# A change to a kernel

A Trainium2 kernel in raw Bass. Each change is traced through the code before it is run; then its result is given, and at the end why.

## The inputs

From the reference program:

~~~python
kernel_name = 'mk_seq_postln_d1_jaxref_r8_2b4ec6'
~~~

The reference program's inputs, by name, type and shape:

~~~text
L0_attn_hidden_states: float32 [8, 1024, 128]
L0_attn_q_w: float32 [1024, 128]
L0_attn_k_w: float32 [256, 128]
L0_attn_v_w: float32 [256, 128]
L0_attn_o_w: float32 [128, 1024]
L0_attn_dw_r: float32 [128, 1, 7]
L0_attn_pw_r: float32 [128, 128]
L0_attn_dw_i: float32 [128, 1, 7]
L0_attn_pw_i: float32 [128, 128]
L0_attn_gate_w: float32 [128, 128]
L0_attn_alpha_raw: float32 [1]
L0_ffn_centroid: float32 [8, 128]
L0_ffn_Wg: float32 [8, 128, 342]
L0_ffn_bg: float32 [8, 342]
L0_ffn_W1: float32 [8, 128, 342]
L0_ffn_b1: float32 [8, 342]
L0_ffn_W2: float32 [8, 342, 128]
L0_ffn_b2: float32 [8, 128]
~~~

## The kernel

This version passes the check below. Parts that the changes do not touch are left out, as marked.

~~~python
from contextlib import ExitStack
import numpy as np
import concourse.bass as bass
from concourse import mybir
P = 128
B, SEQ, D = 8, 1024, 128
C = 64
NC = SEQ // C
FR, FI = C // 2 + 1, C // 2
LOW = 4
HR, HI = FR - LOW, FI - LOW
KS = 7
# ... lines 13 to 15 left out
NT = B * TB
LT = NC * LOW
E, HF, TOPK = 8, 342, 2
# ... lines 19 to 21 left out
ROW = 144
RD = D + E
UNITS = TOPK * NT + NPAIR - 1
ITER = (UNITS + 1) // 2
SETTLE = ITER - NT
UPAD = 2 * ITER
WE = 4 * HF
NORMS = 3
GATS = 4
CT = 16
NCH = NT // CT
EARLY = NCH - 1
BLK = 4
PB = NPAIR // BLK
BR = PB * CT
NF = 16
TQ = 4
# ... lines 39 to 55 left out
def constants():
# ... lines 57 to 65 left out
    high = np.zeros((P, P))
# ... lines 67 to 95 left out
def resident_constants():
# ... lines 97 to 124 left out
    same, earlier = r[:, None] // CT == r[None, :] // CT, r[:, None] % CT < r[None, :] % CT
# ... lines 126 to 135 left out
    parts["unit"] = halves(np.tile(np.arange(UPAD) + 1.0, (P, 1)))
# ... lines 137 to 147 left out
def program(nc, x, qw, kw, vw, ow, dwr, pwr, dwi, pwi, gw, alpha, cent, Wg, bg, W1, b1, W2, b2, cst1, cst2, out):
# ... lines 149 to 153 left out
    ctx = ExitStack()
    with ctx:
        def sb(name, shape, dt=F32):
            return ctx.enter_context(nc.sbuf_tensor(name, shape, dt))
        ps = ctx.enter_context(nc.psum_tensor("ps", [P, 8, 512], F32))
# ... lines 159 to 161 left out
        def short(name, rows=P):
            return con(name, rows).bitcast(BF16)
        ident = con("ident")
        wts = sb("wts", [P, E, WE], F32R)
        w2s = sb("w2s", [HG + 1, E, 3 * D])
# ... lines 167 to 171 left out
        idx = sb("idx", [P, NT], U32)
        steptab = sb("steptab", [1, ITER, 10], I32)
        maskT = sb("maskT", [P, E + 3, NT], BF16)
        OH = sb("OH", [P, NCH, NPAIR, CT], BF16)
        s1, s2, df, ew, dn, w1, w2 = (sb("r_" + k, [P, NT]) for k in ("s1", "s2", "df", "ew", "dn", "w1", "w2"))
        zb = sb("zb", [P, P], BF16)
# ... lines 178 to 183 stand in the diff
def phase1(nc, g):
    ps, cr, ident, wts = (g[k] for k in ("ps", "cr", "ident", "wts"))
    lg, sq, cn, rows_t, x_t, c1 = (g[k] for k in ("lg", "sq", "cn", "rows_t", "x_t", "c1"))
    rows_out, rest_in, bias_out, w_early, xt, yl, nl = (g[k] for k in ("rows_out", "rest_in", "bias_out", "w_early", "xt", "yl", "nl"))
    ctx = ExitStack()
    with ctx:
        def sb(name, shape, dt=F32):
            return ctx.enter_context(nc.sbuf_tensor(name, shape, dt))
        def sem(name):
            return ctx.enter_context(nc.semaphore(name))
# ... lines 194 to 200 left out
        owT = sb("owT", [P, NKV, 2, D])
        pwT = sb("pwT", [P, 3, D])
# ... lines 203 to 209 left out
        xres = sb("xres", [P, TB, D])
        x1s = sb("x1s", [P, TB, D])
# ... lines 212 to 251 left out
        parts = nc.dram_tensor("bias_parts", (2, E, 2 * HF), F32).ap()
# ... lines 253 to 285 left out
        def _(sp):
            sp.dma_start(xt[:, :, :], x_t[0]).then_inc(s["x_in"], 16)
# ... lines 288 to 295 left out
            def step(t, X, Y, T):
                if X:
                    if Y:
                        sp.wait_ge(s["dft_done"], 2 * t)
                        sp.dma_start(xt[:, :, :], x_t[bass.ds(t, 1), :, :, :].rearrange("b p j d -> p (b j) d")).then_inc(s["x_in"], 16)
# ... lines 301 to 311 left out
                if X and not Y:
                    sp.dma_start(cr[:, g["c2"]["gblk"][0]:], g["cst2"][:, g["c2"]["gblk"][0]:]).then_inc(rest_in, 16)
                    sp.dma_start(braw[:, 0:HF], g["bg"]).then_inc(s["bias_in"], 16)
                    sp.dma_start(braw[:, HF:], g["b1"]).then_inc(s["bias_in"], 16)
                if T:
                    sp.wait_ge(s["x1_done"], TB * (t - 1))
                    sp.dma_start(rows_t[bass.ds(t - 2, 1), :, :, 0:D].rearrange("b p j d -> p (b j) d"), x1s[:, :, :]).then_inc(rows_out, 16)
# ... lines 319 to 322 left out
            def tail():
                sp.wait_ge(s["x1_done"], TB * (B - 1))
                sp.dma_start(rows_t[B - 2][:, :, 0:D], x1s[:, :, :]).then_inc(rows_out, 16)
# ... lines 326 to 331 left out
                for k in range(2):
                    sp.dma_start(wts[D - 1:D, :, 2 * k * HF:2 * (k + 1) * HF].bitcast(F32), parts[k:k + 1]).then_inc(bias_out, 16)
            steps(sp, step, tail)
            sp.wait_ge(rows_out, 16 * (B - 1))
            sp.wait_ge(rest_in, 16)
            sp.wait_ge(s["w2_in"], 32 * B)
        @block.tensor
        def _(pe):
# ... lines 340 to 360 left out
            def step(t, X, Y, T):
                def turned(h):
                    pe.wait_ge(s["x1t_ev"], 2 * (t - 2) + h)
                    for j in range(4):
                        mm = pe.transpose(ps[:, 7, j * P:(j + 1) * P], x1s[:, 4 * h + j, :], ident)
                    mm.then_inc(s["t_done"], 1)
# ... lines 367 to 523 left out
        def _(act):
# ... lines 525 to 530 left out
            def spectrum(t):
                for h in range(2):
                    act.wait_ge(s["dft_done"], 2 * t + h + 1)
                    act.wait_ge(s["conv_done"], 2 * t)
                    nc.scalar.activation(XF[:, 8 * h:8 * h + 8, :].rearrange("p c f -> p (c f)"), ps[:, h, :], ACT.Copy).then_inc(s["xr_ev"], 1)
            for h in range(2):
                act.wait_ge(s["dft_done"], h + 1)
                nc.scalar.activation(XF[:, 8 * h:8 * h + 8, :].rearrange("p c f -> p (c f)"), ps[:, h, :], ACT.Copy).then_inc(s["xr_ev"], 1)
# ... lines 539 to 541 left out
            nc.scalar.activation(al[:, :], alz[:, :], ACT.Copy, bias=0.5, scale=0.5).then_inc(s["prep_al"], 1)
            for j in range(2):
                act.wait_ge(s["prep_mm"], 4 * (j + 1))
                nc.scalar.activation(qwT[:, j * 512:(j + 1) * 512], ps[:, 2 + j, :], ACT.Copy).then_inc(s["prep_cp"], 1)
            for j in range(2):
                act.wait_ge(s["prep_mm"], 8 + 4 * (j + 1))
                nc.scalar.activation(owT[:, 2 * j:2 * j + 2, :, :].rearrange("p k h d -> p (k h d)"), ps[:, 4 + j, :],
                                     ACT.Copy).then_inc(s["prep_cp"], 1)
            act.wait_ge(s["prep_mm"], 24)
            for d in range(2):
                nc.scalar.activation(kwT[:, :, d, :], ps[:, 6, 0:256].rearrange("p (k e) -> p k e", k=NKV), ACT.Copy).then_inc(s["prep_cp"], 1)
            nc.scalar.activation(vwT[:, :], ps[:, 6, 256:512], ACT.Copy).then_inc(s["prep_cp"], 1)
            nc.scalar.activation(pwT[:, :, :].rearrange("p a d -> p (a d)"), ps[:, 7, 0:3 * D], ACT.Copy).then_inc(s["prep_cp"], 1)
            nc.scalar.activation(cT[:, 0:E], ps[:, 7, 3 * D:3 * D + E], ACT.Copy, scale=-2.0).then_inc(s["prep_cp"], 1)
            nc.scalar.activation(cT2[:, :], ps[:, 7, 3 * D:3 * D + E], ACT.Square).then_inc(s["prep_cp"], 1)
            act.wait_ge(s["prep_mm"], 25)
            nc.scalar.activation(cn[:, :, :].rearrange("p a e -> p (a e)"), ps[:, 0, 0:2 * E], ACT.Copy).then_inc(s["prep_cp"], 1)
            def step(t, X, Y, T):
                def turned(h):
                    act.wait_ge(s["t_done"], 2 * (t - 2) + h + 1)
                    act.wait_ge(s["r_done"], t - 2)
                    nc.scalar.activation(x1T[:, 4 * h:4 * h + 4, :].rearrange("p j m -> p (j m)"), ps[:, 7, :], ACT.Copy).then_inc(s["x1t_ev"], 1)
# ... lines 564 to 571 left out
                if Y:
                    for i in range(2):
# ... lines 574 to 576 left out
                        nc.scalar.activation(PT[:, i, :, :].rearrange("p k m -> p (k m)"), ps[:, 2 + i, :], ACT.Copy).then_inc(s["pt_ev"], 1)
                if T:
                    spectrum(t)
                if Y:
                    gelu(t - 1, 1, not T)
                    for i in range(2):
# ... lines 583 to 585 left out
                        nc.scalar.activation(OT[:, :, :, i, :], ps[:, 2 + i, :].rearrange("p (k h t) -> p k h t", k=NKV, h=2),
                                             ACT.Copy).then_inc(s["ot_ev"], 1)
                if X:
# ... lines 589 to 592 left out
                    for r in range(2):
                        act.wait_ge(s["proj_done"], 4 * t + r + 1)
                        nc.scalar.activation(QB[:, :, 4 * r:4 * r + 4, :].rearrange("p i n t -> p n i t"),
                                                 ps[:, 4 + r, :].rearrange("p (n i t) -> p n i t", n=4, i=2),
                                                 ACT.Copy).then_inc(s["q_ev"], 1)
                    act.wait_ge(s["proj_done"], 4 * t + 3)
                    nc.scalar.activation(kT[:, :, :, :].rearrange("p k i t -> p (k i t)"), ps[:, 6, :], ACT.Copy).then_inc(s["k_ev"], 1)
                if X:
                    act.wait_ge(s["proj_done"], 4 * t + 4)
                    for d in range(2):
                        q0 = d * HD
                        nc.scalar.activation(VB[q0:q0 + HD, :, :, d, :], ps[q0:q0 + HD, 7, :].rearrange("p (i k e) -> p i k e", i=2, k=NKV),
                                             ACT.Copy).then_inc(s["v_ev"], 1)
# ... lines 606 to 611 left out
                if X:
                    act.wait_ge(s["wsub_done"], t + 1)
                    e = bass.ds(t, 1)
                    nc.scalar.activation(wts[:, e, 0:2 * HF].rearrange("p a h -> p (a h)"), st[:, 0:2 * HF], ACT.Copy).then_inc(s["whi_done"], 1)
# ... lines 616 to 622 left out
                if Y:
                    for h in range(2):
# ... lines 625 to 627 left out
                        nc.scalar.activation(Vs[:, 4 * h:4 * h + 4, :].rearrange("p j d -> p (j d)"), ps[:, 2 + h, :], ACT.Copy).then_inc(s["vs_ev"], 1)
# ... lines 629 to 634 left out
                if X:
# ... lines 636 to 640 left out
                    nc.scalar.activation(gate[:, :], gtan[:, :], ACT.Copy, bias=0.5, scale=0.5).then_inc(s["gate_done"], 1)
# ... lines 642 to 646 left out
                    nc.scalar.activation(xln[:, :, :], XL[:, :, 0, :], ACT.Copy, scale=al[:, 0:1]).then_inc(s["xln_ev"], 1)
            def tail():
                for i in range(2):
                    act.wait_ge(s["pt_done"], 2 * (B - 1) + i + 1)
                    act.wait_ge(s["ot_done"], 2 * (B - 1))
                    nc.scalar.activation(PT[:, i, :, :].rearrange("p k m -> p (k m)"), ps[:, 2 + i, :], ACT.Copy).then_inc(s["pt_ev"], 1)
# ... lines 653 to 655 left out
                for i in range(2):
                    act.wait_ge(s["ot_done"], 2 * (B - 1) + i + 1)
                    act.wait_ge(s["a_done"], B - 1)
                    nc.scalar.activation(OT[:, :, :, i, :], ps[:, 2 + i, :].rearrange("p (k h t) -> p k h t", k=NKV, h=2),
                                         ACT.Copy).then_inc(s["ot_ev"], 1)
                for h in range(2):
                    act.wait_ge(s["vt_done"], 2 * (B - 1) + h + 1)
                    act.wait_ge(s["z_done"], 2 * (B - 1))
                    nc.scalar.activation(Vs[:, 4 * h:4 * h + 4, :].rearrange("p j d -> p (j d)"), ps[:, 2 + h, :], ACT.Copy).then_inc(s["vs_ev"], 1)
# ... lines 665 to 669 left out
                for h in range(2):
                    act.wait_ge(s["t_done"], 2 * (B - 2) + h + 1)
                    act.wait_ge(s["r_done"], B - 2)
                    nc.scalar.activation(x1T[:, 4 * h:4 * h + 4, :].rearrange("p j m -> p (j m)"), ps[:, (7, 5)[h], :], ACT.Copy).then_inc(s["x1t_ev"], 1)
                for h in range(2):
                    act.wait_ge(s["t_done"], 2 * (B - 1) + h + 1)
                    act.wait_ge(s["z_done"], 2 * B)
                    nc.scalar.activation(Vs[:, 4 * h:4 * h + 4, :].rearrange("p j d -> p (j d)"), ps[:, h, :], ACT.Copy).then_inc(s["x1t_ev"], 1)
# ... lines 678 to 683 stand in the diff
            v = nc.vector
            v.memset(ones[:, :], 1.0).then_inc(s["prep_cst"], 1)
            v.memset(cT[:, E:C], 0.0).then_inc(s["ct_zero"], 1)
            v.memset(VB[:, :, :, :, :], 0.0).then_inc(s["prep_cst"], 1)
            v.memset(G[:, :, :, :], 0.0).then_inc(s["prep_cst"], 1)
            v.memset(XL[:, :, :, :], 0.0).then_inc(s["prep_cst"], 1)
# ... lines 690 to 698 left out
            def conv(t, i, first, taps):
                y, x, n, off = ((YR, XR, HR, LOW), (YI, XI, HI, LOW - 1))[i]
                for k in taps:
# ... lines 702 to 708 left out
                    else:
                        dve.wait_ge(s["conv"], 14 * t + 7 * i + k)
                        ins = v.scalar_tensor_tensor(out=y[:, :, k:n], in0=src, scalar=w, in1=y[:, :, k:n], op0=ALU.mult, op1=ALU.add)
# ... lines 712 to 715 left out
            def logits(t):
                dve.wait_ge(s["r_done"], t - 1)
                v.tensor_tensor(lg[:, bass.ds((t - 2) * TB, TB), :], ps[:, 7, :].rearrange("p (j c) -> p j c", j=TB)[:, :, 0:E],
                                cn[:, 0, :].unsqueeze(1).broadcast_to((P, TB, E)), ALU.add).then_inc(s["lg_ev"], 1)
            def finish(t, first, T):
# ... lines 721 to 727 left out
                v.tensor_scalar(ve[:, :], mv[:, :, 1], EPS, None, ALU.add).then_inc(s["seed_done"], 1)
                v.tensor_scalar(vh[:, :], mv[:, :, 1], EPS, 0.5, ALU.add, ALU.mult).then_inc(s["seed_done"], 1)
                if T:
                    logits(t)
            def step(t, X, Y, T):
# ... lines 733 to 747 left out
                if Y:
# ... lines 749 to 751 left out
                    for h in range(2):
                        dve.wait_ge(s["pw_done"], 2 * (t - 1) + h + 1)
                        for i, n in enumerate((HR, HI)):
                            ins = v.tensor_tensor(VT[:, 4 * h:4 * h + 4, i, 0:2 * n].rearrange("p j (c f) -> p j c f", c=2),
# ... lines 756 to 760 left out
                if Y:
                    dve.wait_ge(s["a_done"], t)
                    dve.wait_ge(s["xln_ev"], t)
                    for i, (first, n) in enumerate(((2 * HI, LOW), (2 * HR, LOW - 1))):
                        ins = v.scalar_tensor_tensor(out=VT[:, :, 1 - i, first:C].rearrange("p j (c f) -> p j c f", c=2),
# ... lines 766 to 770 left out
                def scores(i):
# ... lines 772 to 777 left out
                    v.tensor_tensor(Sb[:, i, :, :], sc, mx[:, i, :].unsqueeze(2).broadcast_to((P, NHP, LT)), ALU.subtract).then_inc(s["sub_done"], 1)
# ... lines 779 to 785 left out
                if X:
                    for i in range(2):
                        dve.wait_ge(s["exp_done"], 2 * t + i + 1)
                        v.tensor_reduce(sm[:, i, :], Sb[:, i, :, :], AX, ALU.add).then_inc(s["sum_done"], 1)
                        dve.wait_ge(s["sum_done"], 2 * t + i + 1)
                        v.reciprocal(rs[:, i, :], sm[:, i, :]).then_inc(s["rec_done"], 1)
                        if i == 0:
                            conv(t, 1, not Y, range(4, 5))
                if Y:
# ... lines 795 to 797 left out
                    for h in range(2):
                        dve.wait_ge(s["z_done"], 2 * (t - 1) + h + 1)
                        xr = xres[:, 4 * h:4 * h + 4, :].rearrange("p j d -> p (j d)")
                        v.scalar_tensor_tensor(out=xr, in0=xr, scalar=2.0, in1=ps[:, 2 + h, :], op0=ALU.mult, op1=ALU.add).then_inc(s["zs_done"], 1)
# ... lines 802 to 809 left out
            def link(ins):
                links[0] += 1
                ins.then_inc(s["top_two"], 1)
                dve.wait_ge(s["top_two"], links[0])
            def tail():
# ... lines 815 to 817 left out
                for h in range(2):
                    dve.wait_ge(s["pw_done"], 2 * (B - 1) + h + 1)
                    for i, n in enumerate((HR, HI)):
                        ins = v.tensor_tensor(VT[:, 4 * h:4 * h + 4, i, 0:2 * n].rearrange("p j (c f) -> p j c f", c=2),
# ... lines 822 to 826 left out
                for i, (first, n) in enumerate(((2 * HI, LOW), (2 * HR, LOW - 1))):
                    ins = v.scalar_tensor_tensor(out=VT[:, :, 1 - i, first:C].rearrange("p j (c f) -> p j c f", c=2),
# ... lines 829 to 836 left out
                for h in range(2):
                    dve.wait_ge(s["z_done"], 2 * (B - 1) + h + 1)
                    xr = xt[:, 4 * h:4 * h + 4, :].rearrange("p j d -> p (j d)")
                    v.scalar_tensor_tensor(out=xr, in0=xr, scalar=2.0, in1=ps[:, 2 + h, :], op0=ALU.mult, op1=ALU.add).then_inc(s["zs_done"], 1)
                for j in range(TB):
                    if j % 4 == 0:
                        dve.wait_ge(s["zs_done"], 2 * (B - 1) + j // 4 + 1)
                    v.bn_stats(bn[:, j, :], xt[:, j, :]).then_inc(s["bn_done"], 1)
# ... lines 845 to 848 left out
                v.tensor_scalar(vl[:, :], mvl[:, :, 1], EPS, None, ALU.add).then_inc(s["last_seed"], 1)
                v.tensor_scalar(vhl[:, :], mvl[:, :, 1], EPS, 0.5, ALU.add, ALU.mult).then_inc(s["last_seed"], 1)
# ... lines 851 to 854 left out
                v.tensor_tensor(lg[:, (B - 2) * TB:(B - 1) * TB, :], ps[:, 4, 0:TB * E].rearrange("p (j e) -> p j e", j=TB),
                                cn[:, 0, :].unsqueeze(1).broadcast_to((P, TB, E)), ALU.add).then_inc(s["lg_ev"], 1)
# ... lines 857 to 860 left out
                v.tensor_tensor(last, last, nc8[:, :, :], ALU.add).then_inc(s["lg_ev"], 1)
            steps(dve, step, tail)
        @block.gpsimd
        def _(pool):
# ... lines 865 to 878 left out
            def step(t, X, Y, T):
# ... lines 880 to 884 left out
                if X:
# ... lines 886 to 889 left out
                    for i in range(2):
# ... lines 891 to 893 left out
                        v.tensor_tensor(Pb[:, :, i, :], Sb[:, i, :, :], rs[:, i, :].unsqueeze(2).broadcast_to((P, NHP, LT)), ALU.mult).then_inc(s["pn_done"], 1)
# ... lines 895 to 914 left out
            def tail():
                squares(B - 1)
                pool.wait_ge(s["last_seed"], 2)
                v.tensor_tensor(yl[:, :], vl[:, :], cm[:, :], ALU.pow).then_inc(s["last_root"], 1)
                pool.wait_ge(s["last_root"], 1)
                v.tensor_tensor(yal[:, :], yl[:, :], yl[:, :], ALU.mult).then_inc(s["last_root"], 1)
# ... lines 921 to 925 left out
                v.tensor_tensor(yl[:, :], yl[:, :], ybl[:, :], ALU.mult).then_inc(s["last_root"], 1)
                pool.wait_ge(s["last_root"], 5)
                v.tensor_tensor(yal[:, :], mvl[:, :, 0], yl[:, :], ALU.mult).then_inc(s["last_root"], 1)
                pool.wait_ge(s["last_root"], 6)
                v.tensor_tensor(nl[:, :], c0[:, :], yal[:, :], ALU.subtract).then_inc(s["last_rstd"], 1)
                pool.wait_ge(s["last_rstd"], 1)
                v.tensor_tensor(nc8[:, :, :], nl[:, :].unsqueeze(2).broadcast_to((P, TB, E)), cn[:, 1, :].unsqueeze(1).broadcast_to((P, TB, E)), ALU.mult)\
                 .then_inc(s["last_rstd"], 1)
                pool.wait_ge(s["last_rstd"], 2)
                v.tensor_tensor(nc8[:, :, :], nc8[:, :, :], cn[:, 0, :].unsqueeze(1).broadcast_to((P, TB, E)), ALU.add).then_inc(s["last_rstd"], 1)
                v.tensor_tensor(yal[:, :], yl[:, :], yl[:, :], ALU.mult).then_inc(s["last_root"], 1)
# ... lines 937 to 940 left out
                v.tensor_tensor(g["df"][:, 0:EARLY * CT], g["s2"][:, 0:EARLY * CT], g["s1"][:, 0:EARLY * CT], ALU.subtract)
            steps(pool, step, tail)
def phase2(nc, g):
    with ExitStack() as ctx:
        xs = ctx.enter_context(nc.sbuf_tensor("xs", [P, NT, ROW], F32))
        def sem(name):
            return ctx.enter_context(nc.semaphore(name))
        gat = tuple(sem("gat%d" % i) for i in range(GATS))
        placed, tabled, weights_out = (sem(k) for k in ("placed", "tabled", "weights_out"))
        xh = ctx.enter_context(nc.sbuf_tensor("xh", [P, 2, 2, P], F32R))
        xl = ctx.enter_context(nc.sbuf_tensor("xl", [P, 2, 2, P], F32R))
        hT = ctx.enter_context(nc.sbuf_tensor("hT", [HG + 1, 2, 2, 3, P], F32))
        prep = sem("prep")
        xT = ctx.enter_context(nc.sbuf_tensor("xT", [P, NT * P], F32))
        lohot = xT[:, NT * P // 2:].bitcast(BF16).rearrange("p (q m j) -> p q m j", m=P, j=TQ)
# ... lines 956 to 962 stand in the diff
                 xT=xT, lohot=lohot, hihot2=hihot2, hieq2=hieq2, uhot=uhot, ut=ut, inv2=inv2)
        rest = route(nc, g)
        experts(nc, g, *rest)
def top_two(nc, g, lo, hi, link, second):
    v = nc.vector
    lg, sq, dist, eq, oh1, oh2, m1, m2, km = (g[k] for k in ("lg", "sq", "dist", "eq", "oh1", "oh2", "m1", "m2", "km"))
# ... lines 969 to 972 left out
    def over_e(a):
        return a[:, lo:hi].unsqueeze(2).broadcast_to((P, hi - lo, E))
    def over_t(a):
        return a.unsqueeze(1).broadcast_to((P, hi - lo, E))
    if second:
        link(v.scalar_tensor_tensor(out=part(dist), in0=part(oh1), scalar=-BIG, in1=part(dist), op0=ALU.mult, op1=ALU.add))
    else:
        link(v.tensor_tensor(part(dist), part(lg), over_e(sq), ALU.add))
        link(v.tensor_scalar(part(dist), part(dist), 1e-12, None, ALU.max))
    link(v.tensor_reduce(m[:, lo:hi], part(dist), AX, ALU.max))
    link(v.tensor_tensor(part(eq), part(dist), over_e(m), ALU.is_equal))
    link(v.tensor_tensor(part(eq), part(eq), over_t(rev), ALU.mult))
    link(v.tensor_reduce(km[:, lo:hi], part(eq), AX, ALU.max))
    link(v.tensor_tensor(part(oh), part(eq), over_e(km), ALU.is_equal))
def pair_rows(nc, g, c0, c1, link):
    v = nc.vector
    oh1, oh2, maskT, OH = (g[k] for k in ("oh1", "oh2", "maskT", "OH"))
    lo, hi = c0 * CT, c1 * CT
    v.tensor_tensor(maskT[:, 0:E, lo:hi], oh1[:, lo:hi, :].rearrange("p t e -> p e t"), oh2[:, lo:hi, :].rearrange("p t e -> p e t"), ALU.add)
    link(v.tensor_tensor(maskT[:, E:E + 3, lo:hi], oh1[:, lo:hi, 0:3].rearrange("p t e -> p e t"), oh2[:, lo:hi, 0:3].rearrange("p t e -> p e t"), ALU.add))
    at = 0
    for d in range(1, E // 2 + 1):
        w = E if d < E // 2 else E // 2
        ins = v.tensor_tensor(OH[:, c0:c1, at:at + w, :], maskT[:, 0:w, lo:hi].rearrange("p a (c t) -> p c a t", t=CT),
                              maskT[:, d:d + w, lo:hi].rearrange("p a (c t) -> p c a t", t=CT), ALU.mult)
        at += w
    return ins
def route(nc, g):
# ... lines 1001 to 1007 stand in the diff
    with ExitStack() as ctx:
        def sb(name, shape, dt=F32):
            return ctx.enter_context(nc.sbuf_tensor(name, shape, dt))
        we, wo = (sb(k, [P, NT, E]) for k in ("we", "wo"))
        trs = sb("trs", [P, EARLY, NPAIR, CT], BF16)
        prod = sb("prod", [P, NCH, NPAIR, CT], BF16)
        cntb = sb("cntb", [BR, NCH, BLK], BF16)
        oht = sb("oht", [BR, NCH, BLK * P], BF16)
        tot = sb("tot", [32, 2])
# ... lines 1017 to 1023 stand in the diff
        upos = sb("upos", [P, 4], BF16)
        posi = sb("posi", [P, NT], I32)
        hii = sb("hii", [P, NT], I32)
        hieq1 = sb("hieq1", [P, NQ, NF, TQ], BF16)
        hihot1 = sb("hihot1", [P, NQ, 2, NF, TQ], BF16)
        lob = sb("lob", [P, NT], BF16)
        hib = sb("hib", [P, NT], BF16)
        io4 = short("io4").rearrange("p (m j) -> p m j", j=TQ)
        ulhs = short("ulhs").rearrange("p (e f) -> p e f", f=3)
        cnt, bounds, needs, upto = ps[0:BR, 5, 0:16], ps[0:64, 5, 18:20], ps[:, 5, 24:28], ps[:, 4, 0:4]
        totals, V = ps[0:32, 5, 16:17], ps[0:BR, 7, 64:80]
        def block_of(c, b):
# ... lines 1036 to 1042 stand in the diff
            part = slice(c * NQ // 4, (c + 1) * NQ // 4)
            act.wait_ge(s["high2"], c + 1)
            nc.scalar.activation(hihot2[:, part, 0, :, :], hieq2[:, part, :, :], ACT.Copy, scale=con("part")).then_inc(s["high2_place"], 1)
        def later_inverse(pe, c):
            pe.wait_ge(s["high2_place"], c + 1)
            pe.wait_ge(s["high2_tile"], c + 1)
            for t in range(c * NT // 4, (c + 1) * NT // 4):
                mm = pe.matmul(ps[:, 7, 0:2 * (NT - NF)], lohot[:, t // TQ, :, t % TQ], hihot2[:, t // TQ, :, :, t % TQ].rearrange("p b m -> p (b m)"),
# ... lines 1051 to 1053 left out
        def later_rows(dve):
            n = NT - NF
            dve.wait_ge(s["inverse2"], 1)
            nc.vector.tensor_copy(inv2[:, 0:2 * n], ps[:, 7, 0:2 * n]).then_inc(s["inverse2"], 1)
            dve.wait_ge(s["inverse2"], 2)
            nc.vector.scalar_tensor_tensor(out=idx[:, NF:], in0=inv2[:, n:2 * n], scalar=float(P), in1=inv2[:, 0:n], op0=ALU.mult, op1=ALU.add).then_inc(placed, 1)
        @block.vector
        def _(dve):
            v = nc.vector
            n = [0]
            def link(ins):
                n[0] += 1
                ins.then_inc(s["chain"], 1)
                dve.wait_ge(s["chain"], n[0])
            top_two(nc, g, TE, NT, link, False)
            top_two(nc, g, TE, NT, link, True)
            v.sem_inc(s["late"], 1)
            pair_rows(nc, g, EARLY, NCH, link).then_inc(s["one_hot"], 1)
            dve.wait_ge(s["tri_cp"], EARLY)
            link(v.tensor_tensor(prod[:, 0:EARLY, :, :], trs[:, :, :, :], OH[:, 0:EARLY, :, :], ALU.mult))
            dve.wait_ge(s["counts"], 2)
            v.tensor_copy(cntb[:, EARLY, :], cnt[:, EARLY * BLK:]).then_inc(s["counts_cp"], 1)
            dve.wait_ge(s["sum"], 1)
            v.reciprocal(w1[:, 0:TE], dn[:, 0:TE]).then_inc(s["share"], 1)
            dve.wait_ge(s["totals_cp"], 1)
            dve.wait_ge(s["totals"], 2)
            v.tensor_tensor(tot[:, 1:2], totals, tot[:, 0:1], ALU.add).then_inc(s["totals_cp"], 1)
            dve.wait_ge(s["tri"], NCH)
            link(v.tensor_tensor(prod[:, EARLY, :, :], ps[:, 2, 0:NPAIR * CT].rearrange("p (a t) -> p a t", t=CT), OH[:, EARLY, :, :], ALU.mult))
            link(v.tensor_tensor(prod[:, :, 0:14, :], prod[:, :, 0:14, :], prod[:, :, 14:28, :], ALU.add))
            v.tensor_tensor(prod[:, :, 0:7, :], prod[:, :, 0:7, :], prod[:, :, 7:14, :], ALU.add).then_inc(s["ranks"], 1)
# ... lines 1085 to 1096 stand in the diff
            v.tensor_copy(hib[:, :], hii[:, :])
            link(v.scalar_tensor_tensor(out=lob[:, :], in0=hii[:, :], scalar=-float(P), in1=posi[:, :], op0=ALU.mult, op1=ALU.add))
            def over_m(a, part, m):
                n = part.stop - part.start
                return a.rearrange("p (c j) -> p c j", j=TQ)[:, part, :].unsqueeze(2).broadcast_to((P, n, m, TQ))
            def over_c(part, lo, hi):
                return io4[:, lo:hi, :].unsqueeze(1).broadcast_to((P, part.stop - part.start, hi - lo, TQ))
            every = slice(0, NQ)
            quarters = [slice(c * NQ // 4, (c + 1) * NQ // 4) for c in range(4)]
# ... lines 1106 to 1113 stand in the diff
            dve.wait_ge(s["need"], 1)
            v.tensor_scalar(need[:, :], needs, 0.0, None, ALU.is_gt).then_inc(s["need_cp"], 1)
            low_places(1)
            dve.wait_ge(s["upto"], 1)
            link(v.tensor_tensor(upos[:, :], upto, need[:, :], ALU.mult))
            low_places(2)
            low_places(3)
            v.tensor_tensor(uhot[:, :, :], short("unit").unsqueeze(1).broadcast_to((P, 4, UPAD)), upos[:, :].unsqueeze(2).broadcast_to((P, 4, UPAD)),
                            ALU.is_equal).then_inc(s["unit_hot"], 1)
            dve.wait_ge(s["inverse"], 1)
            link(v.tensor_copy(inv2[:, 0:2 * NF], ps[:, 3, 0:2 * NF]))
            v.scalar_tensor_tensor(out=idx[:, 0:NF], in0=inv2[:, NF:2 * NF], scalar=float(P), in1=inv2[:, 0:NF], op0=ALU.mult, op1=ALU.add).then_inc(placed, 1)
            def later_places(c):
# ... lines 1127 to 1149 stand in the diff
            act.wait_ge(s["exp"], 1)
            nc.scalar.activation(dn[:, 0:TE], ew[:, 0:TE], ACT.Copy, bias=1.0).then_inc(s["sum"], 1)
            act.wait_ge(s["counts"], 1)
            nc.scalar.activation(cntb[:, 0:EARLY, :].rearrange("p c b -> p (c b)"), cnt[:, 0:EARLY * BLK], ACT.Copy).then_inc(s["counts_cp"], 1)
            def scaled(j0, j1):
                for j in range(j0, j1):
                    nc.scalar.activation(xt[:, j, :], xt[:, j, :], ACT.Identity, bias=nl[:, j:j + 1], scale=yl[:, j:j + 1]).then_inc(s["last_x1"], 1)
            def turned(c, bank):
                act.wait_ge(s["turned"], c + 1)
                nc.scalar.activation(oht[:, c, :], ps[0:BR, bank, :], ACT.Copy).then_inc(s["turned_cp"], 1)
            scaled(0, TB // 2)
            for c in range(EARLY):
                act.wait_ge(s["tri"], c + 1)
                nc.scalar.activation(trs[:, c, :, :].rearrange("p a t -> p (a t)"), ps[:, 2 + c, 0:NPAIR * CT], ACT.Copy).then_inc(s["tri_cp"], 1)
            act.wait_ge(s["totals"], 1)
            nc.scalar.activation(tot[:, 0:1], totals, ACT.Copy).then_inc(s["totals_cp"], 1)
            act.wait_ge(s["late"], 1)
            for m, root in ((m1, s1), (m2, s2)):
# ... lines 1168 to 1185 stand in the diff
            def weights(k, lo, hi, done):
                def over_e(a):
                    return a[:, lo:hi].unsqueeze(2).broadcast_to((P, hi - lo, E))
                pool.wait_ge(s["share"], k + 1)
                v.tensor_tensor(w2[:, lo:hi], w1[:, lo:hi], ew[:, lo:hi], ALU.mult).then_inc(s["product"], 1)
                v.tensor_tensor(we[:, lo:hi, :], oh1[:, lo:hi, :], over_e(w1), ALU.mult).then_inc(s["product"], 1)
                pool.wait_ge(s["product"], 3 * k + 1)
# ... lines 1193 to 1199 stand in the diff
            pool.wait_ge(s["weights_early"], 1)
            v.memset(xh[96:P, :, :, :].bitcast(F32), 1.0).then_inc(prep, 1)
            v.memset(xl[96:P, :, :, :].bitcast(F32), 0.0).then_inc(prep, 1)
            v.memset(hT[96:HG + 1, :, :, 0, :], 1.0).then_inc(prep, 1)
            pool.wait_ge(prep, 3)
            v.memset(xs[:, 0, RD:ROW], 0.0).then_inc(prep, 1)
            pool.wait_ge(prep, 4)
            weights(1, TE, NT, s["weights_late"])
        @block.tensor
        def _(pe):
            def tri(c, bank):
                pe.matmul(ps[:, bank, 0:NPAIR * CT], short("tri"), OH[:, c, :, :].rearrange("p a t -> p (a t)"), start=True, stop=True).then_inc(s["tri"], 1)
            def counts(c):
                for b in range(BLK):
                    mm = pe.matmul(cnt[:, c * BLK + b:c * BLK + b + 1], block_of(c, b), onesb[:, :], start=True, stop=True)
                return mm
            def turned(c, bank):
                for b in range(BLK):
                    mm = pe.matmul(ps[0:BR, bank, b * P:(b + 1) * P], block_of(c, b), short("eye"), start=True, stop=True)
                mm.then_inc(s["turned"], 1)
            def totalled(c0, c1):
                for c in range(c0, c1):
                    for b in range(BLK):
                        mm = pe.matmul(totals, short("select", BR)[:, b * 32:(b + 1) * 32], cntb[:, c, b:b + 1],
                                       start=(c == c0 and b == 0), stop=(c == c1 - 1 and b == BLK - 1))
                mm.then_inc(s["totals"], 1)
            Vc = V.rearrange("p (c b) -> p c b", b=BLK)
            for c in range(EARLY):
                mm = counts(c)
            mm.then_inc(s["counts"], 1)
            for c in range(EARLY):
                tri(c, 2 + c)
            for c in range(EARLY):
# ... lines 1233 to 1242 left out
            counts(EARLY).then_inc(s["counts"], 1)
# ... lines 1244 to 1255 left out
            mm.then_inc(s["bounds"], 1)
            pe.wait_ge(s["turned_cp"], 2)
            pe.wait_ge(s["ranks"], 1)
# ... lines 1259 to 1261 left out
            pe.wait_ge(s["turned_cp"], NCH)
            pe.wait_ge(s["split"], 1)
# ... lines 1264 to 1268 left out
            mm.then_inc(s["places"], 1)
            pe.wait_ge(s["present"], 1)
            pe.matmul(needs, prT[:, :], con("inc", 64), start=True, stop=True).then_inc(s["need"], 1)
            def inverse(c):
                pe.wait_ge(s["hot"], c + 1)
                if c == 0:
                    pe.wait_ge(s["high_place"], 1)
                    pe.wait_ge(s["high_tile"], 1)
# ... lines 1277 to 1281 left out
            pe.wait_ge(s["need_cp"], 1)
# ... lines 1283 to 1285 left out
            mm.then_inc(s["upto"], 1)
            inverse(1)
            inverse(2)
            inverse(3).then_inc(s["inverse"], 1)
            pe.wait_ge(s["unit_hot"], 1)
# ... lines 1291 to 1293 left out
            mm.then_inc(s["tables"], 1)
# ... lines 1295 to 1297 left out
        def _(sp):
            for b in range(B):
                if b == EARLY * CT // TB:
                    sp.wait_ge(s["last_x1"], TB)
                    sp.dma_start(rows_t[B - 1][:, :, 0:D], xt[:, :, :]).then_inc(last_out, 16)
                sp.wait_ge(s["weights_early" if b < EARLY * CT // TB else "weights_late"], 1)
                sp.dma_start(rows_t[b][:, :, D:RD], we[:, b * TB:(b + 1) * TB, :]).then_inc(weights_out, 16)
# ... lines 1305 to 1312 left out
def experts(nc, g, later_high, later_inverse, later_rows):
    ps, ident, idx, steptab, rows, out, wts, xs, gat, placed, tabled, prep, block = (
# ... lines 1315 to 1317 left out
    rows_out, last_out, bias_out, weights_out = (g[k] for k in ("rows_out", "last_out", "bias_out", "weights_out"))
# ... lines 1319 to 1322 left out
    with ExitStack() as ctx:
        def sb(name, shape, dt=F32):
            return ctx.enter_context(nc.sbuf_tensor(name, shape, dt))
# ... lines 1326 to 1354 left out
        def _(pool):
# ... lines 1356 to 1362 left out
            def scatter(k):
                pool.wait_ge(s["ys_done"], k + 1)
                v.indirect_dma_start(out_rows, bass.IndirectOffsetOnAxis(idx[:, k:k + 1], 0), xs[:, k, 0:D], None).then_inc(s["scattered"], 16)
            pool.wait_ge(weights_out, 16 * B)
            pool.wait_ge(rows_out, 16 * (B - 1))
            pool.wait_ge(last_out, 16)
# ... lines 1369 to 1372 left out
            for t in range(-1, LAST + 1):
                i = t + 1
                if i == 0:
                    pool.wait_ge(tabled, 1)
                if 0 <= i < ITER:
                    off = offsets(mybir.EngineType.Pool, i, 0, [XTOP] * 2)
                    for u in range(units(i)):
                        pool.wait_ge(s["xh_done"], 2 * i + u + 1)
                        v.tensor_tensor(xl[0:D - 1, i % 2, u, :], xT[0:D - 1, bass.ds(off[u], P)],
                                        xh[0:D - 1, i % 2, u, :].bitcast(F32), ALU.subtract).then_inc(s["xl_done"], 1)
# ... lines 1383 to 1392 left out
        def _(pe):
# ... lines 1394 to 1403 left out
            def turn_in(k):
                if 1 <= k <= NT:
                    pe.wait_ge(s["xT_done"], k)
                if k < NT:
                    pe.wait_ge(gat[k % GATS], 16 * (k // GATS + 1))
                    pe.transpose(turned_at(k), xs[:, k, 0:D], ident).then_inc(s["t_done"], 1)
# ... lines 1410 to 1423 left out
            w1 = {}
            for t in range(-TAHEAD, LAST + 1):
# ... lines 1426 to 1433 left out
                if 0 <= t < ITER:
                    if t == 0:
                        pe.wait_ge(tabled, 1)
# ... lines 1437 to 1439 left out
                    up(t, 0, w1[t]).then_inc(s["g_done"], 1)
                if t == 0:
                    turn_in(1)
                if 0 <= t < ITER:
                    if t:
                        pe.wait_ge(s["h_done"], t)
                    up(t, 1, w1[t]).then_inc(s["a_done"], 1)
# ... lines 1447 to 1449 left out
                if 0 <= t < ITER - 1:
                    w1[t + 1] = offsets(mybir.EngineType.PE, t + 1, 6, [WTOP] * 2 + [VTOP] * 2)
# ... lines 1452 to 1456 left out
                if t >= 2:
# ... lines 1458 to 1461 left out
                    down(t - 2, w1[t - 2])
        @block.scalar
        def _(act):
            def normed(k):
# ... lines 1466 to 1468 left out
                nc.scalar.activation(xs[:, k, 0:D], xs[:, k, 0:D], ACT.Identity, bias=nrm[:, b % 2, j:j + 1],
                                     scale=y0[:, b % 2, j:j + 1]).then_inc(s["ys_done"], 1)
            sent = 0
            for t in range(-TAHEAD, LAST + 1):
                i, k, b = t + 1, t + TAHEAD, t - 1
                if i == -1:
                    act.wait_ge(tabled, 1)
                    first = offsets(mybir.EngineType.Activation, 0, 0, [XTOP] * 2)
                    act.wait_ge(prep, 3)
                if 0 <= i < ITER:
                    off = offsets(mybir.EngineType.Activation, i, 0, [XTOP] * 2) if i else first
                    act.wait_ge(s["xT_done"], min(i + 1, NT))
                    if i >= 2:
                        act.wait_ge(s["a_done"], i - 1)
# ... lines 1483 to 1489 stand in the diff
                    normed(sent)
                    sent += 1
                    n += 1
                if 0 <= t < ITER:
                    act.wait_ge(s["g_done"], t + 1)
                    if t:
                        act.wait_ge(s["h_done"], t)
                    nc.scalar.activation(sg[:, 0:units(t), :], ps[:, 0:units(t), 0:HF], ACT.Silu).then_inc(s["sg_done"], 1)
                if k < NT:
# ... lines 1499 to 1501 left out
                    nc.scalar.activation(xT[:, k * P:(k + 1) * P], turned_at(k), ACT.Copy).then_inc(s["xT_done"], 1)
                if 0 <= b < ITER:
                    act.wait_ge(s["b_done"], b + 1)
                    n = units(b)
                    nc.scalar.activation(hT[0:HG, b % 2, 0:n, :, :].rearrange("p u k m -> p u (k m)"), ps[0:HG, 4:4 + n, 0:3 * P],
                                         ACT.Copy).then_inc(s["hT_done"], 1)
# ... lines 1508 to 1515 left out
        def _(dve):
# ... lines 1517 to 1523 left out
            def piece(b, at):
# ... lines 1525 to 1537 left out
                if at == 1:
                    settled()
                    after(v.tensor_scalar(va[:, 0:n], mv[:, p, 0:n, 1], EPS, None, ALU.add))
# ... lines 1541 to 1544 left out
                if at == 3:
                    settled()
                    after(v.tensor_scalar(y0[:, p, 0:n].bitcast(I32), ya[:, 0:n].bitcast(I32), -1, MAGIC, ALU.mult, ALU.add))
                if 4 <= at < 13:
# ... lines 1549 to 1553 left out
                    if at % 3 == 0:
                        after(v.scalar_tensor_tensor(out=y0[:, p, 0:n], in0=yb[:, 0:n], scalar=1.5, in1=y0[:, p, 0:n], op0=ALU.add, op1=ALU.mult))
# ... lines 1556 to 1564 left out
                        at[:] = [at[0] + 1, 0] if piece(*at) else [at[0], at[1] + 1]
            for t in range(LAST + 1):
                c = t - 2
                if 0 <= t < ITER:
                    dve.wait_ge(s["sg_done"], t + 1)
                    dve.wait_ge(s["a_done"], t + 1)
# ... lines 1571 to 1576 stand in the diff
                    norm(t, False)
                if c >= 0:
                    for u in range(units(c)):
                        dve.wait_ge(s["c_done"], 2 * c + u + 1)
                        if 2 * c + u:
                            dve.wait_ge(s["acc_done"], 2 * c + u)
                        row = xsflat[:, bass.ds(off[u], D)]
                        v.scalar_tensor_tensor(out=row, in0=ps[:, low(c) + u, 0:D], scalar=xsflat[:, bass.ds(off[2 + u], 1)], in1=row,
                                               op0=ALU.mult, op1=ALU.add).then_inc(s["acc_done"], 1)
# ... lines 1586 to 1629 left out
~~~

## The check

Each version is built for the chip and then run in the instruction-level simulator with its race detector on. The run must end, and the outputs must be finite and agree with the reference within bounds. A version can fail by a data race, a semaphore race, a deadlock, NaN or inf, wrong values, a read of memory that it has not written, or a refusal by the build. The simulator fills memory that was never written with NaN and refuses most reads of bytes that still belong to an earlier tile.

## Change 1, to the kernel above

~~~diff
--- before.py
+++ after.py
@@ -178,6 +178,7 @@
         onesb = sb("onesb", [P, 1], BF16)
         xt = sb("xt", [P, TB, D])
         yl, nl = (sb(k, [P, TB]) for k in ("yl", "nl"))
+        mask32 = sb("mask32", [BR, CT, NCH * BLK * 2], BF16)
         rows_out, rest_in, bias_out, last_out, w_early = (ctx.enter_context(nc.semaphore(k)) for k in ("rows_out", "rest_in", "bias_out", "last_out", "w_early"))
         phase1(nc, locals())
         phase2(nc, locals())
@@ -678,6 +679,8 @@
                 act.wait_ge(w_early, 1)
                 for m, root in ((g["m1"], g["s1"]), (g["m2"], g["s2"])):
                     nc.scalar.activation(root[:, 0:EARLY * CT], m[:, 0:EARLY * CT], ACT.Sqrt).then_inc(s["sqrt_early"], 1)
+                act.wait_ge(rest_in, 16)
+                nc.scalar.activation(g["mask32"][:, :, :], g["short"]("mask", BR).unsqueeze(2).broadcast_to((BR, CT, NCH * BLK * 2)), ACT.Copy)
             steps(act, step, tail)
         @block.vector
         def _(dve):
@@ -956,7 +959,7 @@
         hihot2 = xT[:, NT * P // 8:NT * P // 2].bitcast(BF16).rearrange("p (q b m j) -> p q b m j", b=2, m=NT - NF, j=TQ)
         hieq2 = ctx.enter_context(nc.sbuf_tensor("hieq2", [P, NQ, NT - NF, TQ], BF16))
         uhot = ctx.enter_context(nc.sbuf_tensor("uhot", [P, 4, UPAD], BF16))
-        ut = ctx.enter_context(nc.sbuf_tensor("ut", [1, UPAD], F32))
+        ut = ctx.enter_context(nc.sbuf_tensor("ut", [1, 3 * UPAD], F32))
         inv2 = ctx.enter_context(nc.sbuf_tensor("inv2", [P, 2 * NT], F32))
         block = ctx.enter_context(nc.Block())
         g = dict(g, xs=xs, gat=gat, placed=placed, tabled=tabled, weights_out=weights_out, xh=xh, xl=xl, hT=hT, prep=prep, sem=sem, block=block,
@@ -1001,7 +1004,7 @@
     ps, lg, idx, steptab, xs, placed, tabled, weights_out, block, con, short = (
         g[k] for k in ("ps", "lg", "idx", "steptab", "xs", "placed", "tabled", "weights_out", "block", "con", "short"))
     rows_t, xh, xl, hT, prep = (g[k] for k in ("rows_t", "xh", "xl", "hT", "prep"))
-    lohot, hihot2, hieq2, uhot, ut, inv2, xt, yl, nl, last_out = (g[k] for k in ("lohot", "hihot2", "hieq2", "uhot", "ut", "inv2", "xt", "yl", "nl", "last_out"))
+    lohot, hihot2, hieq2, uhot, ut, inv2, xt, yl, nl, mask32, last_out = (g[k] for k in ("lohot", "hihot2", "hieq2", "uhot", "ut", "inv2", "xt", "yl", "nl", "mask32", "last_out"))
     OH, zb, onesb, oh1, oh2, m1, m2 = (g[k] for k in ("OH", "zb", "onesb", "oh1", "oh2", "m1", "m2"))
     s1, s2, df, ew, dn, w1, w2 = (g[k] for k in ("s1", "s2", "df", "ew", "dn", "w1", "w2"))
     TE = EARLY * CT
@@ -1017,7 +1020,6 @@
         bb = sb("bb", [64, 2])
         hl = sb("hl", [BR, NCH * BLK, 2], BF16)
         R = sb("R", [BR, CT, NCH, BLK, 2], BF16)
-        mask32 = sb("mask32", [BR, CT, NCH * BLK * 2], BF16)
         mxs = sb("mxs", [64, P])
         prT = sb("prT", [64, P])
         need = sb("need", [P, 4], BF16)
@@ -1036,7 +1038,7 @@
             return OH[:, c, b * PB:(b + 1) * PB, :].rearrange("p a t -> p (a t)")
         s = {k: g["sem"]("rt_" + k) for k in (
             "chain", "late", "one_hot", "counts", "counts_cp", "tri", "tri_cp", "turned", "turned_cp", "totals", "totals_cp", "firsts", "bounds", "bounds_cp",
-            "split", "present", "places", "need", "need_cp", "upto", "unit_hot", "tables", "high", "high_place", "high_tile", "hot", "inverse", "mask", "ranks", "last_x1",
+            "split", "present", "places", "need", "need_cp", "upto", "unit_hot", "tables", "high", "high_place", "high_tile", "hot", "inverse", "ranks", "last_x1",
             "high2", "high2_place", "high2_tile", "inverse2",
             "sqrt", "difference", "exp", "sum", "share", "product", "weights_early", "weights_late")}
         def later_high(act, c):
@@ -1085,12 +1087,13 @@
             dve.wait_ge(s["firsts"], 1)
             link(v.tensor_copy(hl[:, :, 0], V))
             link(v.tensor_tensor(hl[:, :, 1], V, hl[:, :, 0], ALU.subtract))
-            dve.wait_ge(s["mask"], 1)
             v.tensor_tensor(R[:, :, :, :, :].rearrange("p t c b u -> p t (c b u)"), hl[:, :, :].rearrange("p a u -> p (a u)").unsqueeze(1).broadcast_to((BR, CT, 2 * NCH * BLK)),
                             mask32[:, :, :], ALU.mult).then_inc(s["split"], 1)
             dve.wait_ge(s["bounds_cp"], 1)
             link(v.tensor_scalar(mxs[:, :], con("tfirst", 64), bb[:, 0:1], None, ALU.max))
             v.scalar_tensor_tensor(out=prT[:, :], in0=con("tend", 64), scalar=bb[:, 1:2], in1=mxs[:, :], op0=ALU.min, op1=ALU.is_gt).then_inc(s["present"], 1)
+            dve.wait_ge(s["sum"], 2)
+            v.reciprocal(w1[:, TE:NT], dn[:, TE:NT]).then_inc(s["share"], 1)
             dve.wait_ge(s["places"], 1)
             link(v.tensor_copy(posi[:, :], ps[:, 1, 0:NT]))
             link(v.tensor_scalar(hii[:, :], posi[:, :], 7, None, ALU.arith_shift_right))
@@ -1106,8 +1109,6 @@
             def low_places(c):
                 v.tensor_tensor(lohot[:, quarters[c], :, :], over_c(quarters[c], 0, P), over_m(lob[:, :], quarters[c], P), ALU.is_equal).then_inc(s["hot"], 1)
             v.tensor_tensor(hieq1[:, :, :, :], over_c(every, 0, NF), over_m(hib[:, :], every, NF), ALU.is_equal).then_inc(s["high"], 1)
-            dve.wait_ge(s["sum"], 2)
-            v.reciprocal(w1[:, TE:NT], dn[:, TE:NT]).then_inc(s["share"], 1)
             low_places(0)
             dve.wait_ge(s["high"], 1)
             v.tensor_tensor(hihot1[:, :, 1, :, :], hieq1[:, :, :, :], over_m(short("tiles"), every, NF), ALU.mult).then_inc(s["high_tile"], 1)
@@ -1127,23 +1128,22 @@
                 v.tensor_tensor(hieq2[:, quarters[c], :, :], over_c(quarters[c], NF, NT), over_m(hib[:, :], quarters[c], NT - NF), ALU.is_equal).then_inc(s["high2"], 1)
                 dve.wait_ge(s["high2"], c + 1)
                 v.tensor_tensor(hihot2[:, quarters[c], 1, :, :], hieq2[:, quarters[c], :, :], over_m(short("tiles"), quarters[c], NT - NF), ALU.mult).then_inc(s["high2_tile"], 1)
-            later_places(0)
-            later_places(1)
+            for c in range(3):
+                later_places(c)
             def fields(f):
                 return steptab[:, :, f:f + 2]
             def unit(a):
                 return a.rearrange("p (i u) -> p i u", u=2)
             dve.wait_ge(s["tables"], 1)
-            link(v.tensor_copy(ut[:, :], ps[0:1, 6, 0:UPAD]))
-            uexp, uwt = unit(ps[0:1, 6, UPAD:2 * UPAD]), unit(ps[0:1, 6, 2 * UPAD:3 * UPAD])
-            v.tensor_scalar(fields(0), unit(ut[:, :]), float(P), None, ALU.mult)
-            v.tensor_scalar(fields(2), unit(ut[:, :]), float(ROW), None, ALU.mult)
+            link(v.tensor_copy(ut[:, :], ps[0:1, 6, 0:3 * UPAD]))
+            utile, uexp, uwt = (unit(ut[:, f * UPAD:(f + 1) * UPAD]) for f in range(3))
+            v.tensor_scalar(fields(0), utile, float(P), None, ALU.mult)
             v.tensor_scalar(fields(6), uexp, float(WE), None, ALU.mult)
-            v.tensor_scalar(fields(8), uexp, float(3 * D), None, ALU.mult)
-            link(v.tensor_scalar(ut[:, :], ut[:, :], float(ROW), float(D + E), ALU.mult, ALU.add))
-            v.tensor_tensor(fields(4), uwt, unit(ut[:, :]), ALU.add).then_inc(tabled, 1)
-            later_places(2)
+            v.tensor_scalar(fields(8), uexp, float(3 * D), None, ALU.mult).then_inc(tabled, 1)
             later_places(3)
+            v.tensor_scalar(fields(2), utile, float(ROW), None, ALU.mult)
+            link(v.tensor_scalar(utile, utile, float(ROW), float(D + E), ALU.mult, ALU.add))
+            v.tensor_tensor(fields(4), uwt, utile, ALU.add).then_inc(tabled, 1)
         @block.scalar
         def _(act):
             nc.scalar.activation(ew[:, 0:TE], df[:, 0:TE], ACT.Exp).then_inc(s["exp"], 1)
@@ -1168,18 +1168,19 @@
                 nc.scalar.activation(root[:, TE:NT], m[:, TE:NT], ACT.Sqrt).then_inc(s["sqrt"], 1)
             for c in range(EARLY):
                 turned(c, (0, 1, 6)[c])
-            turned(EARLY, 0)
-            act.wait_ge(s["bounds"], 1)
-            nc.scalar.activation(bb[:, :], bounds, ACT.Copy).then_inc(s["bounds_cp"], 1)
             act.wait_ge(s["difference"], 1)
             nc.scalar.activation(ew[:, TE:NT], df[:, TE:NT], ACT.Exp).then_inc(s["exp"], 1)
             act.wait_ge(s["exp"], 2)
             nc.scalar.activation(dn[:, TE:NT], ew[:, TE:NT], ACT.Copy, bias=1.0).then_inc(s["sum"], 1)
+            turned(EARLY, 0)
+            act.wait_ge(s["bounds"], 1)
+            nc.scalar.activation(bb[:, :], bounds, ACT.Copy).then_inc(s["bounds_cp"], 1)
             scaled(TB // 2, TB)
             act.wait_ge(s["high"], 1)
             nc.scalar.activation(hihot1[:, :, 0, :, :], hieq1[:, :, :, :], ACT.Copy, scale=con("part")).then_inc(s["high_place"], 1)
-            later_high(act, 0)
-            later_high(act, 1)
+            nc.scalar.activation(bb[:, :], bb[:, :], ACT.Silu)
+            for c in range(3):
+                later_high(act, c)
         @block.gpsimd
         def _(pool):
             v = nc.gpsimd
@@ -1193,7 +1194,6 @@
                 v.tensor_tensor(wo[:, lo:hi, :], oh2[:, lo:hi, :], over_e(w2), ALU.mult).then_inc(s["product"], 1)
                 pool.wait_ge(s["product"], 3 * k + 3)
                 v.tensor_tensor(we[:, lo:hi, :], we[:, lo:hi, :], wo[:, lo:hi, :], ALU.add).then_inc(done, 1)
-            v.tensor_copy(mask32[:, :, :], short("mask", BR).unsqueeze(2).broadcast_to((BR, CT, NCH * BLK * 2))).then_inc(s["mask"], 1)
             pool.wait_ge(s["sqrt"], 2)
             v.tensor_tensor(df[:, TE:NT], s2[:, TE:NT], s1[:, TE:NT], ALU.subtract).then_inc(s["difference"], 1)
             weights(0, 0, TE, s["weights_early"])
@@ -1483,7 +1483,6 @@
                     for u in range(units(i)):
                         nc.scalar.activation(xh[0:D - 1, i % 2, u, :], xT[0:D - 1, bass.ds(off[u], P)], ACT.Copy).then_inc(s["xh_done"], 1)
                     if i == 0:
-                        later_high(act, 2)
                         later_high(act, 3)
                 n = 0
                 while t < ITER - 1 and sent < NT and n < 2 and out_by[group_of[sent]] + 2 <= t:
@@ -1571,6 +1570,8 @@
                     v.tensor_tensor(h[:, t % 2, 0:units(t), :], ps[:, 2:2 + units(t), 0:HF], sg[:, 0:units(t), :], ALU.mult).then_inc(s["h_done"], 1)
                 if t == 0:
                     later_rows(dve)
+                if c == 0:
+                    dve.wait_ge(tabled, 2)
                 if c >= 0:
                     off = offsets(mybir.EngineType.DVE, c, 2, [RTOP] * 2 + [RTOP + D + E] * 2)
                 if t < ITER:
~~~

### Trace

1. The diff, in order.
- `mask32` [112,16,32] BF16 moves to `program` scope.
- The phase 1 ACT `tail` waits `rest_in` 16 and writes `mask32`.
- `ut` grows from UPAD to 3*UPAD.
- `route` takes `mask32` from `g`; its local buffer and the semaphore `mask` go.
- DVE drops the wait on `mask`. The wait on `sum` 2 and the late reciprocal move up before `places`.
- DVE runs `later_places(0..2)` before `tables`. It copies all of bank 6 (0:468) to `ut`, incs `tabled` after fields 0, 6, 8, runs `later_places(3)`, then writes fields 2, 4 and incs `tabled` again.
- ACT does the late Exp and sum before `turned(EARLY, 0)`, adds a Silu on `bb`, and does `later_high` 0..2 in `route`.
- Pool loses the mask copy.
- `experts`: ACT keeps only `later_high(act, 3)`; DVE waits `tabled` 2 at c == 0.

2. Constants. NT = 64, NPAIR = 28, UNITS = 155, ITER = 78, UPAD = 156, NCH = 4, PB = 7, BR = 112. `ut` is now 468 floats, below the 512 of a PSUM bank, so `ps[0:1, 6, 0:3 * UPAD]` stays in bank 6. The old code read those same three slices, so they are written before `tables`. Growth is 1248 B for `ut`. `mask32` (1024 B) is now live in phase 1 and in `experts` too. The full total cannot be formed, since many allocations are left out.

3. Who writes `mask32` before `R` reads it? `nc.scalar.activation(g["mask32"][:, :, :], ...)` covers all of [112,16,32]. Its source is `short("mask", BR)` in `cr`, a broadcast from SBUF, legal for ScalarE. `g` is `program`'s `locals()`, which holds both `short` and the new name. SP issues the load counted by `rest_in` in its `X and not Y` step, t = 0, so `rest_in` reaches 16 without needing ACT's tail. Whether `mask` lies at or after `gblk` is left out; an earlier position would be in the portion loaded at the start.

4. Does anything order that write before DVE's read, with no increment on it? In phase 2 DVE passes `dve.wait_ge(s["tri_cp"], EARLY)` before `R`. Those increments come from ACT copies queued after the mask write. The Trainium skill's PSUM page states that the ScalarE queue is strict FIFO and that engine-attached updates fire on completion. The later wait on `sum` adds nothing needed here; the phase boundary lies between them as well. Closed by `tri_cp`.

5. Can the moved `sum` wait make a cycle? DVE waits `bounds_cp` 1, then issues `present`, then waits `sum` 2. ACT gives `sum` 2 after `exp` 2, which needs `difference`, which Pool gives after `sqrt` 2. ACT gives `sqrt` after `late`, which DVE raised much earlier. ACT's waits on `turned` 1..3 for early chunks concern PE products of the early `OH`. Pool's first wait is now `sqrt`. Then ACT goes to `turned(EARLY, 0)` and `bounds`, which need no later DVE result than `totals_cp` and the early chain. `bounds_cp` follows and DVE continues. `share` 2 follows from `sum` 2. Pool's `weights(0)` reads `w1[:, 0:TE]` while DVE writes `w1[:, TE:NT]`, columns 48:64; disjoint. No cycle.

6. The Silu on `bb`: does it race with DVE's reads? DVE reads `bb[:, 0:1]` for `mxs` and `bb[:, 1:2]` for `prT`. ACT first passes `act.wait_ge(s["high"], 1)`, incremented by the `hieq1` compare, queued on DVE after `prT` and after several `link` waits. The reads are over. The same-engine read of `bb` after ACT's Copy is covered: DVE waited on `bounds_cp` before raising `high`, so the Copy has completed. All [64,2] were written from `bounds`; finite values give a finite result and nobody reads it. In `experts`, buffers may reuse `bb`'s bytes, but `h` is written after `sg_done`, from ACT instructions behind the Silu. Other overlay writers are in left-out lines.

7. `later_high(act, 2)` in `route`: it waits `high2` 3. DVE raises that in `later_places(2)`, after the `inverse` wait. `inverse` needs `high_place`, which ACT gives before any `later_high`. So ACT waits while DVE proceeds unaided. `later_high(act, 3)` at i == 0 waits `high2` 4; DVE runs `later_places(3)` just after the first `tabled`, without waiting on ACT. `hihot2` starts at xT column 1024, k = 8, and `lohot` at k = 32; the quarters are written no later relative to ACT's xT writes than before.

8. The split of `tabled`. At 1, fields 0,1 and 6..9 are finished: the increment sits on fields 8, the last of three in-order DVE writes. ACT and Pool read `offsets(..., i, 0, [XTOP] * 2)`, fields 0,1. PE reads from field 6 four values, 6..9. DVE reads `offsets(mybir.EngineType.DVE, c, 2, ...)`, fields 2..5, after `dve.wait_ge(tabled, 2)` at c == 0, t = 2. Later c = 1 and c = 77 come behind that wait. Both increments come from DVE in queue order, so level 1 means only the first.

9. Do late writes of fields 2..5 clash with PE, ACT or Pool loads? For row i the bytes are 40i+8 to 40i+23, against 40i..40i+7 and 40i+24..40i+39. Disjoint for i = 0, 1 and 77. The strides interleave, so the only residual risk is a detector coarser than bytes.

10. Arithmetic: `utile` is read for fields 0 and 2 before `link(v.tensor_scalar(utile, utile, float(ROW), float(D + E), ...))` rewrites it, then fields 4 adds `uwt`. The initial `link` copy is completed before any of the three views is read. Values equal the old ones. Between first and second increments `later_places(3)` touches `hib`, `hieq2`, `hihot2` only. PSUM bank 6 is released sooner than before.

11. Remaining places. Late `ew` and `dn` are columns 48:64, written before their readers. `turned(EARLY, 0)` reads bank 0 later, yet PE's `pe.wait_ge(s["turned_cp"], NCH)` still precedes `places`. `bounds` in bank 5 is read before `bounds_cp`, and PE's `needs` in that bank waits on `present`, behind it.

12. Weighing. No fault is found. The riskiest access is the early release of `steptab` with fields 2..5 still to be written, closed by disjoint fields and `dve.wait_ge(tabled, 2)`. Unseen remain the SBUF total and the placement of `mask` in `cr`. The forecast is a pass.

Verdict before the run: it passes the check (chance of passing: 84 in 100).

### Result

The version passed the check. It also gave the right result on a Trainium2 chip.

## Why change 1 passed

A near version failed with a data race:

~~~text
PsumBankConflict: PSUM bank conflict (core 0): PE WRITE(ps) and the earlier DVE READ(ps) both use PSUM bank 6, partitions 0-31, and nothing orders them: the earlier instruction is DVE instruction #514 and engine PE is only synchronized with DVE instructions through #509.
Prior Instruction I-1913 : DVE TensorTensor wait:S[rt_chain]>=27 out=[dt.int32@steptab_set+4:[[780, 1], [10, 78], [1, 2]]] in=[dt.float32@ps_set+3384:[[4096, 1], [1, 156]], dt.float32@ut_set:[[156, 1], [1, 156]]] op=AluOpType.add  update:S[tabled]++1
[cut]
~~~

From that version to this one:

~~~diff
--- before.py
+++ after.py
@@ -960,5 +960,5 @@
         hieq2 = ctx.enter_context(nc.sbuf_tensor("hieq2", [P, NQ, NT - NF, TQ], BF16))
         uhot = ctx.enter_context(nc.sbuf_tensor("uhot", [P, 4, UPAD], BF16))
-        ut = ctx.enter_context(nc.sbuf_tensor("ut", [1, UPAD], F32))
+        ut = ctx.enter_context(nc.sbuf_tensor("ut", [1, 3 * UPAD], F32))
         inv2 = ctx.enter_context(nc.sbuf_tensor("inv2", [P, 2 * NT], F32))
         block = ctx.enter_context(nc.Block())
@@ -1136,13 +1136,13 @@
                 return a.rearrange("p (i u) -> p i u", u=2)
             dve.wait_ge(s["tables"], 1)
-            link(v.tensor_copy(ut[:, :], ps[0:1, 6, 0:UPAD]))
-            uexp, uwt = unit(ps[0:1, 6, UPAD:2 * UPAD]), unit(ps[0:1, 6, 2 * UPAD:3 * UPAD])
-            v.tensor_scalar(fields(0), unit(ut[:, :]), float(P), None, ALU.mult)
+            link(v.tensor_copy(ut[:, :], ps[0:1, 6, 0:3 * UPAD]))
+            utile, uexp, uwt = (unit(ut[:, f * UPAD:(f + 1) * UPAD]) for f in range(3))
+            v.tensor_scalar(fields(0), utile, float(P), None, ALU.mult)
             v.tensor_scalar(fields(6), uexp, float(WE), None, ALU.mult)
             v.tensor_scalar(fields(8), uexp, float(3 * D), None, ALU.mult).then_inc(tabled, 1)
             later_places(3)
-            v.tensor_scalar(fields(2), unit(ut[:, :]), float(ROW), None, ALU.mult)
-            link(v.tensor_scalar(ut[:, :], ut[:, :], float(ROW), float(D + E), ALU.mult, ALU.add))
-            v.tensor_tensor(fields(4), uwt, unit(ut[:, :]), ALU.add).then_inc(tabled, 1)
+            v.tensor_scalar(fields(2), utile, float(ROW), None, ALU.mult)
+            link(v.tensor_scalar(utile, utile, float(ROW), float(D + E), ALU.mult, ALU.add))
+            v.tensor_tensor(fields(4), uwt, utile, ALU.add).then_inc(tabled, 1)
         @block.scalar
         def _(act):
~~~

`tabled` 1 now frees PE to start on PSUM bank 6 before DVE has finished the step table. Only two increments exist: the first on `fields(8)`, the second on `fields(4)`. PE waits only `pe.wait_ge(tabled, 1)`.

The line that keeps this right is `link(v.tensor_copy(ut[:, :], ps[0:1, 6, 0:3 * UPAD]))`. It is DVE's last read of bank 6 for the tables and completes before the first increment. The table writes that follow read `ut` in SBUF.

The near version copied only `0:UPAD` and left `uwt` in PSUM. Its message names the `fields(4)` add: input `ps_set+3384` is 3072 + 312, so column 2 * 156 of bank 6, with `update:S[tabled]++1`. That is DVE #514, and PE was synchronized only through #509. Counting back over the add, the `ut` rewrite, `fields(2)` and the two instructions of `later_places(3)` gives #509 as `fields(8)`, an inference that fits. The PE write itself is cut from the message, so which one is not settled.

The rule is in the message and the Trainium skill's PSUM page: two engines on one bank and quadrant need an order, whatever the columns. Before change 1 the only `tabled` increment sat on that add, after the last bank read. The near version on a chip: not run.

The trace in hindsight. The forecast was right. Step 10 holds the deciding fact, "PSUM bank 6 is released sooner than before", but gives it one sentence and never tests PE's wait at `tabled` 1 against bank 6. Step 12 names `steptab` as the riskiest access instead.

Step 10 has one false claim: `later_places(3)` "touches `hib`, `hieq2`, `hihot2` only". It also reads `io4` and `short("tiles")`. Step 1 calls columns 0:468 "all of bank 6"; they are the three table slices, and a bank holds 512 columns, as step 2 says.

The pass settles for the simulator the doubts over space, the `mask` position and interleaved `steptab` fields; the chip gave the right result. Step 5 on `bounds`, step 3 on the load and step 8 on `offsets` rested partly on left-out lines.

To carry over. When a completion increment is moved earlier to release another engine, list every PSUM access that the signalling engine still has after it, and check that the released engine does not use the same bank and quadrant with nothing else ordering the two. Copying all needed slices to SBUF before the increment closes it here.
